# A change to a kernel

A Trainium2 kernel in raw Bass. Each change is traced through the code before it is run; then its result is given, and at the end why.

## The inputs

The reference program's inputs, by name, type and shape:

~~~text
x: float32 [64, 64, 1024]
cond_512: float32 [64, 128]
L0_cond_weights: float32 [4, 64, 64, 3]
L0_cond_biases: float32 [4, 64]
L0_cond_mod_w: float32 [4, 64, 128]
L0_cond_mod_b: float32 [4, 64]
L1_cond_weights: float32 [4, 64, 64, 3]
L1_cond_biases: float32 [4, 64]
L1_cond_mod_w: float32 [4, 64, 128]
L1_cond_mod_b: float32 [4, 64]
L2_cond_weights: float32 [4, 64, 64, 3]
L2_cond_biases: float32 [4, 64]
L2_cond_mod_w: float32 [4, 64, 128]
L2_cond_mod_b: float32 [4, 64]
L3_cond_weights: float32 [4, 64, 64, 3]
L3_cond_biases: float32 [4, 64]
L3_cond_mod_w: float32 [4, 64, 128]
L3_cond_mod_b: float32 [4, 64]
~~~

## The kernel

This version passes the check below. Parts that the changes do not touch are left out, as marked.

~~~python
from contextlib import ExitStack
import numpy as np
import concourse.bass as bass
from concourse import mybir
F32 = mybir.dt.float32
F32R = mybir.dt.float32r
ALU = mybir.AluOpType
ACT = mybir.ActivationFunctionType
IDENT = ACT.Identity
NB, C, L, SD = 64, 64, 1024, 128
NBLK, NLAY, K = 4, 4, 3
NL = NBLK * NLAY
SCALE = 1.0 / float(np.sqrt(C * K ** 2))
EPS = 1e-8
M = L // 2
XW = M + 1
ZPAD = 2
GS = 8
NG = NB // GS
NR = 3
QS = 4
STEPS = [(2 * (p // (2 * NBLK)) + p % 2, (p // 2) % NBLK) for p in range(NG * NBLK)]
NS = len(STEPS)
NN = NS * GS
NQ = NN // QS
# ... lines 26 to 32 stand in the diff
OFF_MW, OFF_W1T, OFF_W2, OFF_WT, OFF_W1N, OFF_W0 = 0, 256, 448, 704, 1280, 1472
PACK = OFF_WT
WALL = OFF_W0 + 4 * C
YT, OT, ST = 0, 8 * C, 17 * C
NSET = 6 * C
SMALL = NB + 2 * NL + 7 * K + 2 * 8 * K
LT = {0: 0, 2: 1, 3: 2}
NJ = 7
ALLBLUR = [1, 6, 15, 20, 15, 6, 1]
ZP, OP, VG, EP = 0, 2, 4, 6
def blur_table():
    t = np.zeros((2 * C, NJ * K), np.float32)
    for half in range(2):
# ... lines 46 to 55 left out
    for half in range(2):
# ... lines 57 to 68 left out
def build(nc, x, pack, taps, w3in, small, sets, out):
    ctx = ExitStack()
    with ctx:
# ... lines 72 to 76 left out
        pk = sb("pk", [128, NBLK, WALL])
        w3f = sb("w3f", [128, NBLK, 2, C])
        misc = sb("misc", [128, SMALL])
        beta = sb("beta", [128, NB])[:, :]
        w0h = sb("w0h", [128, NBLK, 4, C], F32R)
        w0l = sb("w0l", [128, NBLK, 4, C], F32R)
        w2h = sb("w2h", [128, NBLK, 4, C], F32R)
        w2l = sb("w2l", [128, NBLK, 4, C], F32R)
        w2d = sb("w2d", [128, NBLK, 4, C], F32R)
        rh = sb("rh", [128, NBLK, NJ, C], F32R)
        rl = sb("rl", [128, NBLK, NJ, C], F32R)
        w2dl = sb("w2dl", [128, NBLK, 4, C], F32R)
        rd = sb("rd", [128, NBLK, NJ - 1, C], F32R)
        rdl = sb("rdl", [128, NBLK, NJ - 1, C], F32R)
        names = ["S0", "T1", "bz", "bx", "E1", "E2", "D3", "ub", "sbb", "c3"]
        tab = {n: sb(f"t_{n}", [128, NBLK, NB]) for n in names}
# ... lines 93 to 96 left out
        zh = [sb(f"zh{i}", [128, M + 4], F32R) for i in range(2)]
        zl = [sb(f"zl{i}", [128, M + 4], F32R) for i in range(2)]
        w3q = sb("w3q", [128, 2, QS, C])
        w3h = sb("w3h", [128, 2, QS, C], F32R)
        w3l = sb("w3l", [128, QS, C], F32R)
# ... lines 102 to 105 left out
        gh = [sb(f"gh{i}", [128, QS // 2, 8, C], F32R) for i in range(3)]
        gl = [sb(f"gl{i}", [128, QS // 2, 8, C], F32R) for i in range(3)]
# ... lines 108 to 112 left out
        uq = sb("uq", [128, PS])
        oe = sb("oe", [128, PS, 2])
        en = sb("en", [128, 2, PS, 2])
        def xcols(lo, n):
            return X[:, 2 * GS:3 * GS, :].rearrange("p s m -> p (s m)")[:, lo:lo + n]
        LC = NLAY * C
        wsq = xcols(0, LC * K)[0:C].rearrange("p (l t c) -> p l t c", l=NLAY, t=K)
        wsum = wsq[:, :, 0, :]
        ssq = xcols(LC * K, LC)[0:C].rearrange("p (l b) -> p l b", l=NLAY)
        sall, dall, var, tmp = (xcols(LC * K + (1 + i) * LC, LC).rearrange("p (l b) -> p l b", l=NLAY) for i in range(4))
# ... lines 123 to 128 stand in the diff
        ecoef = misc[:, NB + 2 * NL + 7 * K:SMALL].rearrange("p (i j t) -> p i j t", i=2, t=K)
        mwT = pk[:, :, OFF_MW:OFF_W1T].rearrange("p k (l c) -> p k l c", l=NLAY)
        w1T = pk[:, :, OFF_W1T:OFF_W2].rearrange("p k (t c) -> p k t c", t=K)
        w2f = pk[:, :, OFF_W2:OFF_WT].rearrange("p k (j c) -> p k j c", j=4)
        wT2 = pk[:, :, OFF_WT:OFF_W1N].rearrange("p k (l t c) -> p k l t c", l=3, t=K)
        wT = wT2[0:C]
        w1n = pk[:, :, OFF_W1N:OFF_W0].rearrange("p k (t c) -> p k t c", t=K)
        w0f = pk[:, :, OFF_W0:WALL].rearrange("p k (j c) -> p k j c", j=4)
        yt = pk[:, :, YT:YT + 8 * C].rearrange("p k (j c) -> p k j c", j=8)
        ot = pk[:, :, OT:OT + 8 * C].rearrange("p k (j c) -> p k j c", j=8)
# ... lines 139 to 150 stand in the diff
            "dve_set", "chp"]}
        s_pack = [sem(f"s_pack{k}") for k in range(NBLK)]
        s_taps = [sem(f"s_taps{k}") for k in range(NBLK)]
# ... lines 154 to 157 left out
        def where(n):
            st, i = divmod(n, GS)
            g, k = STEPS[st]
            return st, k, g * GS + i, (g % NR) * GS + i
# ... lines 162 to 173 left out
        def v_at(n):
            q, i = divmod(n + V_LEAD, QS)
            return q if i == 0 and 0 <= q < NQ else None
        def g_at(n):
            q, i = divmod(n + G_LEAD, QS)
            return q if i == 0 and 0 <= q < NQ else None
# ... lines 180 to 182 left out
        def finished_at(n):
# ... lines 184 to 189 left out
            for j in range(GS):
                s2 = (n - max(j + 2, 4)) // GS
                if (n - max(j + 2, 4)) % GS == 0 and 0 <= s2 < NS and s2 % 2 == 1 and STEPS[s2][1] == NBLK - 1:
# ... lines 193 to 210 stand in the diff
            def load(b):
                p, use = pair_of(b)
                if use > 1:
# ... lines 214 to 220 stand in the diff
                p, use = pair_of(b)
# ... lines 222 to 237 stand in the diff
                if n < NN and loads_at(n) is not None:
                    load(loads_at(n))
            for b in range(NB - NR * GS, NB, 2):
                p, use = pair_of(b)
                sp.wait_ge(s_out[p], 32 * use)
        @block.tensor
        def _(pe):
# ... lines 245 to 249 left out
            def setup(k, stage):
                if stage == STYLE:
                    pe.wait_ge(s_pack[k], 16)
                    if k >= 2:
                        pe.wait_ge(s["ov"], k - 1)
                    for l in range(NLAY):
                        m = twice(l * NB, NB, mwT[:, k, l, :], styleT)
# ... lines 257 to 262 stand in the diff
                elif stage == BIAS_U:
                    pe.wait_ge(s["bv1"], k + 1)
                    if k >= 1:
# ... lines 266 to 273 left out
                elif stage == BIAS_S:
                    pe.wait_ge(s["bv2"], k + 1)
                    if k >= 1:
                        pe.wait_ge(s["ov"], k)
                    for t in range(K):
                        m = twice(512, NB, wT[:, k, LT[3], t, :], bv[:, 1, :], t == 0, t == K - 1)
# ... lines 280 to 287 stand in the diff
                return pe.matmul(out_ap, al, bh, start=False, stop=last, skip_group_check=True)
            def stacked(out_ap, ah, al, b, first, last):
                pe.matmul(out_ap, ah, b, start=first, stop=False, skip_group_check=True)
                return pe.matmul(out_ap, al, b, start=False, stop=last, skip_group_check=True)
            def conv0(n):
# ... lines 293 to 299 stand in the diff
                    w = slice(2 * d, 2 * d + 2)
                    m = products(ps[:, ZP + b, :], w0h[:, k, w, :], w0l[:, k, w, :],
                                 xh[b][:, d:d + M], xl[b][:, d:d + M], d == 0, d == 1)
                m.then_inc(s["conv0"], 1)
            def convg(n):
                q, i, b = n // QS, n % QS, n % 2
                pe.wait_ge(s["zlo"], n + 1)
                if i % 2 == 0:
                    pe.wait_ge(s["ghs"], 2 * q + 1 + i // 2)
                    pe.wait_ge(s["gl"], 2 * q + 1 + i // 2)
                if n >= 2:
                    pe.wait_ge(s["xnew"], n - 1)
                for j, d in enumerate((1, 0, -1, -2)):
                    c = slice(ZPAD + d, ZPAD + d + M)
                    m = products(ps[:, OP + b, :], gh[n // 2 % 3][:, n % 2, 2 * j:2 * j + 2, :], gl[n // 2 % 3][:, n % 2, 2 * j:2 * j + 2, :],
                                 zh[b][:, c], zl[b][:, c], j == 0, j == 3)
                m.then_inc(s["convg"], 1)
            def v_products(q):
# ... lines 318 to 323 stand in the diff
                b = ps[:, VG + 1, 0:QS * C].rearrange("p (s c) -> p s c", s=QS)
                for o, c, first in ((a[:, 0], slice(0, 2), True), (a[:, 1], slice(2, 4), False)):
                    products(o, w2h[:, k, c, :], w2l[:, k, c, :], w3h[:, 0], w3l[:, :, :], first, False)
                for o, c, first in ((a[:, 1], slice(0, 2), False), (b, slice(2, 4), True)):
                    m = stacked(o, w2d[:, k, c, :], w2dl[:, k, c, :], w3h[:, 1], first, True)
                m.then_inc(s["V"], 1)
            def g_products(q):
# ... lines 331 to 336 stand in the diff
                        for o in range(3):
                            if 4 * sg - 2 * o - 6 != 2 * jw - 8:
                                continue
                            sr = 3 - sg
                            bank, at = VG + sr // 2, (sr % 2) * QS * C
# ... lines 342 to 352 left out
            def edge(p, stage):
                k = STEPS[2 * p][1]
                started = min(NBLK, p + 2)
                if stage == 0:
                    pe.wait_ge(s["xg"], 2 * p + 2)
                    pe.wait_ge(s["sq"], started)
# ... lines 359 to 362 left out
                                      skip_group_check=True)
                    m.then_inc(s["zE"], 1)
# ... lines 365 to 371 stand in the diff
                        m = pe.matmul(o, yt[:, k, 2 * tile:2 * tile + 2, :], zv[:, :, :, at:at + 2], start=(tile < 2),
                                      stop=(tile >= 2), skip_group_check=True)
                    m.then_inc(s["yE"], 1)
                elif stage == 2:
                    pe.wait_ge(s["ye"], p + 1)
                    pe.wait_ge(s["bv2"], min(NBLK, p + 1))
# ... lines 378 to 380 left out
                    for d in range(K):
                        m = pe.matmul(o, st_[:, k, 2 * d:2 * d + 2, :], yv[:, :, :, d:d + 3], start=(d == 0),
                                      stop=(d == K - 1), skip_group_check=True)
# ... lines 384 to 398 stand in the diff
                if g_at(n) is not None:
                    g_products(g_at(n))
# ... lines 401 to 407 stand in the diff
                if v_at(n) is not None:
# ... lines 409 to 444 stand in the diff
                else:
                    act.wait_ge(s["xnew"], n - 2 * GS + 1)
                    act.wait_ge(s["eap"], applied(st - 2))
                if n >= 2:
                    act.wait_ge(s["conv0"], n - 1)
                act.activation(xh[n % 2][:, 0:XW], X[:, sl, :], ACT.Copy, scale=tab["S0"][:, k, b:b + 1]) \
                    .then_inc(s["xhi"], 1)
# ... lines 452 to 458 stand in the diff
                               bias=tab["bx"][:, k, b:b + 1]).then_inc(s["zhi"], 1)
            def xb(n):
                st, k, b, sl = where(n)
                act.wait_ge(s["xlo"], n + 1)
                act.wait_ge(s["xg"], st + 1)
                act.activation(X[:, sl, :], X[:, sl, :], IDENT, bias=Bk[:, NBLK, b:b + 1]).then_inc(s["xb"], 1)
            def w3hi(q):
                act.wait_ge(s["w3q"], q + 1)
                if q >= 1:
                    act.wait_ge(s["V"], q)
                act.activation(w3h[:, :, :, :], w3q[:, :, :, :], ACT.Copy).then_inc(s["w3h"], 1)
            def vhi(q):
                act.wait_ge(s["vf"], q + 1)
                if q >= 1:
                    act.wait_ge(s["G"], q)
                act.activation(vh[:, :, :, :], vf[:, :, :, :], ACT.Copy).then_inc(s["vh"], 1)
            def ghi(h):
                act.wait_ge(s["gp"], h // 2 + 1)
                if h >= 3:
                    act.wait_ge(s["convg"], 2 * (h - 2))
                src, dst = gp[:, 2 * (h % 2):2 * (h % 2) + 2, :, :], gh[h % 3]
# ... lines 480 to 503 stand in the diff
            chain = [0]
            def link(ins):
                chain[0] += 1
                ins.then_inc(s["dve_set"], 1)
                dve.wait_ge(s["dve_set"], chain[0])
# ... lines 509 to 557 stand in the diff
                        dve.tensor_copy(T["bx"], T["bz"])
                    dve.tensor_copy(bv[:, 0, :], T["ub"][0:C]).then_inc(s["bv1"], 1)
                elif stage in (R_TAP0, R_TAP1, R_TAP2):
# ... lines 561 to 564 left out
                    if t == 1:
                        link(dve.tensor_tensor(rf[0], rf[0], rf[1], ALU.add))
# ... lines 567 to 580 stand in the diff
                    ins.then_inc(s["rt"], 1)
                elif stage == BIAS_U:
# ... lines 583 to 585 left out
                    link(dve.tensor_tensor(bv[:, 1, :], fl[0:C, 0:NB], T["E2"][0:C], ALU.mult))
                    dve.tensor_tensor(bv[:, 1, :], bv[:, 1, :], T["sbb"][0:C], ALU.add).then_inc(s["bv2"], 1)
                elif stage == BIAS_S:
                    dve.wait_ge(s["bp2"], k + 1)
                    link(dve.tensor_tensor(T["c3"], fl[:, 512:512 + NB], T["D3"], ALU.mult))
                    link(dve.tensor_tensor(beta, T["c3"], ch(bi[3]), ALU.add))
                    link(dve.tensor_scalar(T["c3"], T["c3"], -1.0, None, ALU.mult))
# ... lines 593 to 601 stand in the diff
                dve.scalar_tensor_tensor(xl[n % 2][:, 0:XW], X[:, sl, :], tab["S0"][:, k, b:b + 1],
                                         xh[n % 2][:, 0:XW].bitcast(F32), ALU.mult, ALU.subtract).then_inc(s["xlo"], 1)
            def zlo(n):
                st, k, b, sl = where(n)
                dve.wait_ge(s["zhi"], n + 1)
                dve.scalar_tensor_tensor(zl[n % 2][:, ZPAD:ZPAD + M], ps[:, ZP + n % 2, :], tab["bx"][:, k, b:b + 1],
                                         zh[n % 2][:, ZPAD:ZPAD + M].bitcast(F32), ALU.add, ALU.subtract) \
                    .then_inc(s["zlo"], 1)
            def xnew(n):
                st, k, b, sl = where(n)
                dve.wait_ge(s["convg"], n + 1)
                dve.wait_ge(s["xg"], st + 1)
                if k == NBLK - 1:
                    dve.wait_ge(s["xb"], b + 1)
                dve.scalar_tensor_tensor(X[:, sl, 1:M], ps[:, OP + n % 2, 1:M], tab["D3"][:, k, b:b + 1], X[:, sl, 1:M],
                                         ALU.mult, ALU.add).then_inc(s["xnew"], 1)
            def vfull(q):
                st, k, b, sl = where(q * QS)
                dve.wait_ge(s["V"], q + 1)
                if q >= 1:
                    dve.wait_ge(s["vl"], q)
                e = tab["E1"][:, k, b:b + QS].unsqueeze(1).unsqueeze(3).broadcast_to([128, 3, QS, C])
                pv = ps[:, VG:VG + 2, :].rearrange("p k (o s c) -> p (k o) s c", s=QS, c=C)[:, 0:3]
                dve.tensor_tensor(vf[:, :, :, :], pv, e, ALU.mult).then_inc(s["vf"], 1)
            def vlo(q):
                dve.wait_ge(s["vh"], q + 1)
                hi = vh[:, :, :, :].bitcast(F32)
                dve.tensor_tensor(vh[C:128, 2], vf[0:C, 2], hi[0:C, 2], ALU.subtract)
                dve.tensor_tensor(vl[:, :, :, :], vf[:, 0:2], hi[:, 0:2], ALU.subtract).then_inc(s["vl"], 1)
            def gscale(q):
                st, k, b, sl = where(q * QS)
                dve.wait_ge(s["G"], q + 1)
                if q >= 1:
                    dve.wait_ge(s["ghs"], 2 * q)
                pg = ps[:, VG:VG + 2, :].rearrange("p k (o s c) -> p s (k o) c", s=QS, c=C)
                t1 = tab["T1"][:, k, b:b + QS].unsqueeze(2).unsqueeze(3).broadcast_to([128, QS, 4, C])
                dve.tensor_tensor(gp[:, :, :, :], pg, t1, ALU.mult).then_inc(s["gp"], 1)
            def glo(h):
                dve.wait_ge(s["gh"], h + 1)
                dst = gl[h % 3]
                dve.tensor_tensor(dst[:, :, 0:8:2, :], gp[:, 2 * (h % 2):2 * (h % 2) + 2, :, :],
                                  gh[h % 3][:, :, 0:8:2, :].bitcast(F32), ALU.subtract).then_inc(s["glr"], 1)
                dve.wait_ge(s["glr"], h + 1)
                dve.tensor_copy(dst[C:128, :, 1:8:2, :], dst[0:C, :, 0:8:2, :].bitcast(F32))
                dve.tensor_copy(dst[0:C, :, 1:6:2, :], dst[C:128, :, 2:8:2, :].bitcast(F32)).then_inc(s["gl"], 1)
            def edge(p, stage):
# ... lines 648 to 654 left out
                if stage == 0:
                    dve.wait_ge(s["zE"], p + 1)
                    dve.tensor_tensor(ze[:, :, 1:7], ps[:, EP, 0:PS * 6].rearrange("p (s c) -> p s c", s=PS),
                                      t("bz", 6), ALU.add).then_inc(s["zv"], 1)
                elif stage == 1:
                    dve.wait_ge(s["yE"], p + 1)
                    dve.tensor_tensor(ye[:, :, 1:9].rearrange("p s (q a) -> p s q a", a=2),
                                      ps[:, EP + 1, 0:PS * 8].rearrange("p (a s q) -> p s q a", a=2, s=PS),
                                      t("E1", 4, 2), ALU.mult).then_inc(s["yv"], 1)
                elif stage == 2:
                    dve.wait_ge(s["sE"], p + 1)
                    dve.tensor_tensor(se[:, :, 1:7], ps[:, EP, 0:PS * 6].rearrange("p (s c) -> p s c", s=PS),
                                      t("E2", 6), ALU.mult).then_inc(s["sv"], 1)
                else:
# ... lines 669 to 682 stand in the diff
                    setup(k, stage)
                if edge_at(n)[0] is not None:
                    edge(*edge_at(n))
# ... lines 686 to 699 stand in the diff
            def fence():
                for name, n in open_.items():
                    pool.wait_ge(s[name], n)
                open_.clear()
# ... lines 704 to 722 stand in the diff
            def w3lo(q):
                pool.wait_ge(s["w3h"], q + 1)
                fence()
# ... lines 726 to 743 stand in the diff
            def gather(st):
                g, k = STEPS[st]
# ... lines 746 to 750 left out
                pool.wait_ge(s["tabs"], k + 1)
# ... lines 752 to 758 left out
                sig(pool.tensor_scalar(uq[:, r], tab["ub"][:, k, b:b + GS], -0.125, None, ALU.mult))
# ... lines 760 to 766 left out
                sig(pool.tensor_tensor(xe[:, r], xe[:, r], tab["S0"][:, k, b:b + GS].unsqueeze(2).broadcast_to([128, GS, 8]),
                                       ALU.mult), "xg")
# ... lines 769 to 780 left out
                link(pool.tensor_tensor(yf, yf, tab["ub"][:, k, b:b + PS].unsqueeze(2).broadcast_to([128, PS, 8]), ALU.add))
# ... lines 782 to 789 left out
                sig(pool.tensor_tensor(sf, sf, tab["sbb"][:, k, b:b + PS].unsqueeze(2).broadcast_to([128, PS, 6]), ALU.add), "se")
# ... lines 791 to 808 left out
            def finish(n):
                st, k, b, sl = where(n)
                pool.wait_ge(s["xnew"], n + 1)
                ev = ends_of(st)[:, b % GS, :]
                fence()
# ... lines 814 to 827 stand in the diff
                    gather(st + 1)
# ... lines 829 to 841 stand in the diff
def kernel(**inputs):
    import concourse.bacc as bacc
# ... lines 844 to 854 left out
    pack = np.zeros((NBLK, 128, PACK), np.float32)
    taps = np.zeros((NBLK, 128, WALL - PACK), np.float32)
    sets = np.zeros((NBLK, 128, 6, C), np.float32)
    w3in = np.zeros((128, NBLK, 2, C), np.float32)
# ... lines 859 to 900 left out
~~~

## The check

Each version is built for the chip and then run in the instruction-level simulator with its race detector on. The run must end, and the outputs must be finite and agree with the reference within bounds. A version can fail by a data race, a semaphore race, a deadlock, NaN or inf, wrong values, a read of memory that it has not written, or a refusal by the build. The simulator fills memory that was never written with NaN and refuses most reads of bytes that still belong to an earlier tile.

## Change 1, to the kernel above

~~~diff
--- before.py
+++ after.py
@@ -26,7 +26,10 @@
 V_LEAD, G_LEAD = 7, 4
 EDGE_SLOTS = (3, 4, 6, 7)
 PS = 2 * GS
-BUILD_SLOTS = (12, 15)
+PARTS = (slice(2, 3), slice(0, 2), slice(3, 4))
+NPART = len(PARTS)
+BUILD = {12: ((0, 0), (0, 1)), 15: ((0, 2), (1, 0)), 16: ((1, 1),), 19: ((1, 2),)}
+BUILD_FIRST = {0: ((0, 0), (0, 1)), 1: ((0, 2),), 2: ((1, 0), (1, 1)), 3: ((1, 2),)}
 SQUARES, STYLE, DEMOD, NEWTON, TABLES, BIAS_U, BIAS_S, SPLIT_W, R_TAP0, R_TAP1, R_TAP2, SPLIT_R, RECIP = range(13)
 SETUP_SLOTS = {0: (SQUARES, R_TAP0), 1: (STYLE,), 2: (DEMOD,), 3: (RECIP, R_TAP1), 4: (NEWTON,), 6: (R_TAP2,), 7: (TABLES,),
                8: (SPLIT_W,), 9: (BIAS_U,), 10: (BIAS_S,), 11: (SPLIT_R,)}
@@ -123,6 +126,7 @@
         bv = xcols(LC * (K + 5), 3 * NB)[0:C].rearrange("p (i b) -> p i b", i=3)
         rf = [xcols(LC * (K + 6) + i * NJ * C, NJ * C).rearrange("p (j c) -> p j c", j=NJ) for i in range(2)]
         etmp = xcols(LC * (K + 6) + 2 * NJ * C, 8 * C).rearrange("p (j c) -> p j c", j=8)
+        rp = [rf[1], xcols(LC * (K + 6) + 2 * NJ * C, NJ * C).rearrange("p (j c) -> p j c", j=NJ)]
         styleT = misc[:, 0:NB]
         vec = misc[:, NB:NB + 2 * NL]
         coef = misc[:, NB + 2 * NL:NB + 2 * NL + 7 * K]
@@ -139,12 +143,12 @@
         st_ = pk[:, :, ST:ST + NSET].rearrange("p k (j c) -> p k j c", j=6)
         s = {n: sem(f"s_{n}") for n in [
             "c_small", "w3in",
-            "wh", "wl", "rf", "rhi", "rt", "wsq",
-            "Sp", "sq", "Dp", "var", "rcp", "sqrt",
+            "w2hi", "w0hi", "wl", "w2l", "w0l", "rp", "rf", "rhi", "rl", "rt", "wsq", "w2f", "wa", "w0f", "wb", "w3rest",
+            "ws", "Sp", "sq", "Dp", "var", "rcp", "sqrt", "e2", "warm",
             "bv1", "bp1", "bv2", "bp2", "tabs",
             "z0",
             "xhi", "xlo", "conv0", "zhi", "zlo", "convg", "xnew",
-            "xb", "oed", "et",
+            "xb", "oed", "ety", "eto",
             "w3q", "w3h", "w3l", "V", "vf", "vh", "vl", "G", "gp", "gh", "ghs", "glr", "gl",
             "xg", "zE", "zv", "ze", "yE", "yv", "ye", "sE", "sv", "se", "oE", "ov", "en",
             "eap",
@@ -193,18 +197,13 @@
                     done.append(s2 * GS + j)
             return done
         def setup_at(n):
-            if n < 0:
-                return 0, {FIRST: (BIAS_U,), FIRST + 1: (BIAS_S,)}.get(n, ())
-            k, i = n // (2 * GS) + 1, n % (2 * GS)
-            return (k, SETUP_SLOTS.get(i, ())) if 0 <= n and k < NBLK else (None, ())
+            k, i = n // PS + 1, n % PS
+            return (k, SETUP_SLOTS.get(i, ())) if k < NBLK else (None, ())
         def build_at(n):
-            if n == -1:
-                return 0, (0, 1)
-            k, i = n // PS + 1, n % PS
-            return (k, (BUILD_SLOTS.index(i),)) if n >= 0 and k < NBLK and i in BUILD_SLOTS else (None, ())
+            at = [(0, step) for step in BUILD_FIRST.get(n, ())]
+            return at + [(k, step) for k in range(1, NBLK) for step in BUILD.get(n - (k - 1) * PS, ())]
         def sets_at(n):
-            return n // PS if n >= 0 and n % PS == 0 and n // PS < NBLK else None
-        FIRST = -V_LEAD
+            return n // PS if n >= 0 and n % PS == 4 and n // PS < NBLK else None
         block = ctx.enter_context(nc.Block())
         @block.sync
         def _(sp):
@@ -214,7 +213,7 @@
                     sp.wait_ge(s_out[p], 32 * (use - 1))
                 elif b >= 2 * GS:
                     sp.wait_ge(s["tabs"], NBLK)
-                    sp.wait_ge(s["et"], NBLK)
+                    sp.wait_ge(s["eto"], NBLK)
                 sl = b % (NR * GS)
                 sp.dma_start(X[:, sl:sl + 2, :], x[b:b + 2].rearrange("b p m -> p b m")).then_inc(s_in[p], 16)
             def store(b):
@@ -222,16 +221,21 @@
                 sp.wait_ge(s["oed"], b + 1)
                 sp.dma_start(out[b], X[:, b % (NR * GS), :]).then_inc(s_out[p], 16)
             sp.dma_start(misc[:, :], small).then_inc(s["c_small"], 16)
-            sp.dma_start(pk[:, 0, PACK:WALL], taps[0]).then_inc(s_taps[0], 16)
-            for b in range(0, 2 * GS, 2):
+            sp.dma_start(pk[0:C, 0, OFF_WT:OFF_W1N], taps[0, 0:C, 0:OFF_W1N - OFF_WT]).then_inc(s["wa"], 16)
+            load(0)
+            sp.dma_start(pk[:, 0, OFF_W0:WALL], taps[0, :, OFF_W0 - PACK:]).then_inc(s["w0f"], 16)
+            sp.dma_start(pk[C:128, 0, OFF_WT:OFF_W1N], taps[0, C:128, 0:OFF_W1N - OFF_WT]).then_inc(s["wb"], 16)
+            sp.dma_start(pk[:, 0, OFF_W1N:OFF_W0], taps[0, :, OFF_W1N - PACK:OFF_W0 - PACK]).then_inc(s["wb"], 16)
+            for b in range(2, 2 * GS, 2):
                 load(b)
+            sp.dma_start(w3f[:, 1:, :, :].rearrange("p k j c -> p (k j c)"), w3in[:, 2 * C:]).then_inc(s["w3rest"], 16)
             for k in range(1, NBLK):
                 sp.dma_start(pk[:, k, 0:PACK], pack[k]).then_inc(s_pack[k], 16)
                 sp.dma_start(pk[:, k, PACK:WALL], taps[k]).then_inc(s_taps[k], 16)
             for n in range(NN + 2):
                 if n < NN and sets_at(n) is not None:
                     k = sets_at(n)
-                    sp.wait_ge(s["et"], k + 1)
+                    sp.wait_ge(s["eto"], k + 1)
                     sp.dma_start(pk[:, k, ST:ST + NSET], sets[k]).then_inc(s_sets[k], 16)
                 for m in finished_at(n):
                     store(where(m)[2])
@@ -257,6 +261,7 @@
                     m.then_inc(s["Sp"], 1)
                 elif stage == DEMOD:
                     pe.wait_ge(s["sq"], k + 1)
+                    pe.wait_ge(s["ws"], k + 1)
                     for l in range(NLAY):
                         m = twice(512 + l * NB, NB, wsum[:, 3 if l == 1 else LT[l], :], ssq[:, l, :])
                     m.then_inc(s["Dp"], 1)
@@ -280,8 +285,8 @@
                     m.then_inc(s["bp2"], 1)
             pe.wait_ge(s["c_small"], 16)
             setup(0, STYLE)
+            pe.wait_ge(s["wa"], 16)
             setup(0, DEMOD)
-            pe.wait_ge(s["z0"], 1)
             def products(out_ap, ah, al, bh, bl, first, last):
                 pe.matmul(out_ap, ah, bh, start=first, stop=False, skip_group_check=True)
                 pe.matmul(out_ap, ah, bl, start=False, stop=False, skip_group_check=True)
@@ -293,7 +298,7 @@
                 k, b = where(n)[1], n % 2
                 pe.wait_ge(s["xlo"], n + 1)
                 if n % GS == 0:
-                    pe.wait_ge(s["wl"], k + 1)
+                    pe.wait_ge(s["w0l"], k + 1)
                 if n >= 2:
                     pe.wait_ge(s["zlo"], n - 1)
                 for d in range(2):
@@ -318,6 +323,7 @@
                 k = STEPS[q * QS // GS][1]
                 pe.wait_ge(s["w3l"], q + 1)
                 pe.wait_ge(s["wl"], k + 1)
+                pe.wait_ge(s["w2l"], k + 1)
                 if q >= 1:
                     pe.wait_ge(s["gp"], q)
                 a = ps[:, VG, :].rearrange("p (o s c) -> p o s c", o=2, s=QS)
@@ -331,6 +337,7 @@
                 k = STEPS[q * QS // GS][1]
                 pe.wait_ge(s["vl"], q + 1)
                 pe.wait_ge(s["rt"], k + 1)
+                pe.wait_ge(s["rl"], k + 1)
                 seen = set()
                 for jw in range(NJ - 1):
                     for sg in range(4):
@@ -365,7 +372,7 @@
                 elif stage == 1:
                     pe.wait_ge(s["ze"], p + 1)
                     pe.wait_ge(s["var"], started)
-                    pe.wait_ge(s["et"], k + 1)
+                    pe.wait_ge(s["ety"], k + 1)
                     zv = ze[:, :, :].rearrange("p s (e c) -> p s e c", e=2)
                     for tile, ab, at in ((0, 0, 0), (2, 0, 1), (1, 1, 1), (3, 1, 2)):
                         o = ps[:, EP + 1, ab * PS * 4:(ab + 1) * PS * 4].rearrange("p (s e c) -> p s e c", s=PS, e=2)
@@ -384,15 +391,26 @@
                     m.then_inc(s["sE"], 1)
                 else:
                     pe.wait_ge(s["se"], p + 1)
+                    pe.wait_ge(s["eto"], k + 1)
                     o = ps[:, EP + 1, 0:PS * 2].rearrange("p (s e) -> p s e", s=PS)
                     sv_ = se[:, :, :].rearrange("p s (e c) -> p s e c", e=2)
                     for tile in range(4):
                         m = pe.matmul(o, ot[:, k, 2 * tile:2 * tile + 2, :], sv_[:, :, :, tile], start=(tile == 0),
                                       stop=(tile == 3), skip_group_check=True)
                     m.then_inc(s["oE"], 1)
-            for n in range(FIRST, NN):
-                if 0 < n + 1 < NN or n == -2:
-                    conv0(max(n + 1, 0))
+            v_products(0)
+            conv0(0)
+            conv0(1)
+            g_products(0)
+            setup(0, BIAS_U)
+            v_products(1)
+            setup(0, BIAS_S)
+            pe.wait_ge(s["z0"], 1)
+            for n in range(NN):
+                if n == 0:
+                    convg(n)
+                elif n + 1 < NN:
+                    conv0(n + 1)
                 k, stages = setup_at(n)
                 for stage in stages:
                     setup(k, stage)
@@ -401,7 +419,7 @@
                 st, stage = edge_at(n)
                 if st is not None and stage < 3:
                     edge(st, stage)
-                if n >= 0:
+                if n > 0:
                     convg(n)
                 if st is not None and stage == 3:
                     edge(st, stage)
@@ -409,36 +427,45 @@
                     v_products(v_at(n))
         @block.scalar
         def _(act):
-            act.dma_start(pk[:, 0, 0:PACK], pack[0]).then_inc(s_pack[0], 16)
-            act.dma_start(w3f[:, :, :, :].rearrange("p k j c -> p (k j c)"), w3in).then_inc(s["w3in"], 16)
+            act.dma_start(pk[:, 0, 0:OFF_W2], pack[0, :, 0:OFF_W2]).then_inc(s_pack[0], 16)
+            act.dma_start(pk[:, 0, OFF_W2:OFF_WT], pack[0, :, OFF_W2:OFF_WT]).then_inc(s["w2f"], 16)
+            act.dma_start(w3f[:, 0, :, :].rearrange("p j c -> p (j c)"), w3in[:, 0:2 * C]).then_inc(s["w3in"], 16)
+            def squares(k):
+                act.activation(wsq[:, 0:3], wT[:, k], ACT.Square)
+                if k == 0:
+                    act.wait_ge(s_pack[0], 16)
+                act.activation(wsq[:, 3], w1T[0:C, k], ACT.Square).then_inc(s["wsq"], 1)
+            def w2hi(k):
+                act.activation(w2h[:, k], w2f[:, k], ACT.Copy)
+                for h in range(2):
+                    ins = act.activation(w2d[h * C:(h + 1) * C, k], w2f[0:C, k], ACT.Copy)
+                ins.then_inc(s["w2hi"], 1)
+            def w0hi(k):
+                act.activation(w0h[:, k], w0f[:, k], ACT.Copy).then_inc(s["w0hi"], 1)
+            def rhi(k):
+                act.wait_ge(s["rf"], k + 1)
+                act.activation(rh[:, k, :, :], rf[0], ACT.Copy)
+                for h in range(2):
+                    ins = act.activation(rd[h * C:(h + 1) * C, k], rf[0][0:C, 1:NJ], ACT.Copy)
+                ins.then_inc(s["rhi"], 1)
+            def root(l, count):
+                act.wait_ge(s["rcp"], count)
+                act.activation(dall[:, l, :], tmp[:, l, :], ACT.Sqrt).then_inc(s["sqrt"], 1)
             def setup(k, stage):
                 if stage == SQUARES:
                     act.wait_ge(s_pack[k], 16)
                     act.wait_ge(s_taps[k], 16)
-                    if k >= 1:
-                        act.wait_ge(s["Dp"], k)
-                        act.activation(wsq[:, 3], w1T[0:C, k], ACT.Square)
-                        act.activation(wsq[:, 0:3], wT[:, k], ACT.Square).then_inc(s["wsq"], 1)
-                    act.activation(w2h[:, k], w2f[:, k], ACT.Copy)
-                    act.activation(w0h[:, k], w0f[:, k], ACT.Copy)
-                    for h in range(2):
-                        ins = act.activation(w2d[h * C:(h + 1) * C, k], w2f[0:C, k], ACT.Copy)
-                    ins.then_inc(s["wh"], 1)
+                    act.wait_ge(s["Dp"], k)
+                    squares(k)
+                    w2hi(k)
+                    w0hi(k)
+                elif stage == RECIP:
+                    root(slice(0, NLAY), k + NPART)
                 elif stage == SPLIT_W:
-                    act.wait_ge(s["rf"], k + 1)
-                    act.activation(rh[:, k, :, :], rf[0], ACT.Copy)
-                    for h in range(2):
-                        ins = act.activation(rd[h * C:(h + 1) * C, k], rf[0][0:C, 1:NJ], ACT.Copy)
-                    ins.then_inc(s["rhi"], 1)
-                elif stage == RECIP:
-                    act.wait_ge(s["rcp"], k + 1)
-                    act.activation(dall, tmp, ACT.Sqrt).then_inc(s["sqrt"], 1)
-            setup(0, SQUARES)
-            setup(0, RECIP)
-            act.wait_ge(s["z0"], 1)
+                    rhi(k)
             def xhi(n):
                 st, k, b, sl = where(n)
-                act.wait_ge(s["bv1"], k + 1)
+                act.wait_ge(s["sq"], k + 1)
                 if k == 0:
                     p, use = pair_of(b)
                     act.wait_ge(s_in[p], 16 * use)
@@ -452,7 +479,7 @@
             def zhi(n):
                 st, k, b, sl = where(n)
                 act.wait_ge(s["conv0"], n + 1)
-                act.wait_ge(s["tabs"], k + 1)
+                act.wait_ge(s["bv2" if k else "bv1"], k + 1)
                 if n >= 2:
                     act.wait_ge(s["convg"], n - 1)
                 act.activation(zh[n % 2][:, ZPAD:ZPAD + M], ps[:, ZP + n % 2, :], IDENT,
@@ -480,24 +507,44 @@
                 act.activation(dst[:, :, 0:8:2, :], src, ACT.Copy).then_inc(s["gh"], 1)
                 act.activation(dst[C:128, :, 1:8:2, :], src[0:C], ACT.Copy)
                 act.activation(dst[0:C, :, 1:6:2, :], src[C:128, :, 1:4, :], ACT.Copy).then_inc(s["ghs"], 1)
+            act.wait_ge(s["warm"], 1)
+            act.activation(uq[:, :], uq[:, :], ACT.Sqrt)
+            act.wait_ge(s["wa"], 16)
+            squares(0)
+            act.wait_ge(s["w2f"], 16)
+            w2hi(0)
+            root(PARTS[0], 1)
+            rhi(0)
+            act.wait_ge(s["w0f"], 16)
+            w0hi(0)
             w3hi(0)
-            setup(0, SPLIT_W)
-            for n in range(FIRST, NN):
-                if 0 <= n + 2 < NN:
+            xhi(0)
+            root(PARTS[1], 2)
+            root(PARTS[2], 3)
+            vhi(0)
+            xhi(1)
+            act.wait_ge(s["z0"], 1)
+            zhi(0)
+            w3hi(1)
+            ghi(0)
+            ghi(1)
+            vhi(1)
+            for n in range(NN):
+                if n + 2 < NN:
                     xhi(n + 2)
-                if 0 <= n + 1 < NN:
+                if n + 1 < NN:
                     zhi(n + 1)
                 for half in range(2):
-                    if g_at(n - 1 - half) is not None:
+                    if n - 1 - half >= 0 and g_at(n - 1 - half) is not None:
                         ghi(2 * g_at(n - 1 - half) + half)
-                if v_at(n - 1) is not None:
+                if n >= 1 and v_at(n - 1) is not None:
                     vhi(v_at(n - 1))
                 k, stages = setup_at(n)
                 for stage in stages:
                     setup(k, stage)
-                if v_at(n + 1) is not None and v_at(n + 1) > 0:
+                if v_at(n + 1) is not None:
                     w3hi(v_at(n + 1))
-                if n >= 0 and where(n)[1] == NBLK - 1:
+                if where(n)[1] == NBLK - 1:
                     xb(n)
         @block.vector
         def _(dve):
@@ -509,49 +556,48 @@
             def bc(a, n):
                 return a.unsqueeze(2).broadcast_to([a.shape[0], a.shape[1], n])
             fl = ps[:, EP:EP + 2, :].rearrange("p k n -> p (k n)")
+            def recip(l, count):
+                dve.wait_ge(s["var"], max(1, count - NPART + 1))
+                dve.reciprocal(tmp[:, l, :], var[:, l, :]).then_inc(s["rcp"], 1)
+            def newton(l, count):
+                dve.wait_ge(s["sqrt"], count)
+                a, b, c = tmp[:, l, :], dall[:, l, :], var[:, l, :]
+                link(dve.scalar_tensor_tensor(a, b, -0.5 * SCALE, b, ALU.mult, ALU.mult))
+                link(dve.tensor_tensor(a, a, c, ALU.mult))
+                link(dve.scalar_tensor_tensor(b, a, 1.5 * SCALE, b, ALU.add, ALU.mult))
             def setup(k, stage):
                 T = {n: t[:, k, :] for n, t in tab.items()}
                 mb, bi = vec[:, 4 * k:4 * k + 4], [vec[:, NL + 4 * k + l:NL + 4 * k + l + 1] for l in range(NLAY)]
                 def ch(a):
                     return a.broadcast_to([128, NB])
                 if stage == SQUARES:
-                    if k >= 1:
-                        dve.wait_ge(s["wsq"], k)
-                    else:
-                        dve.wait_ge(s_taps[k], 16)
-                        dve.wait_ge(s_pack[k], 16)
-                        dve.tensor_tensor(wsq[:, 0:3], wT[:, k], wT[:, k], ALU.mult)
-                        link(dve.tensor_tensor(wsq[:, 3], w1T[0:C, k], w1T[0:C, k], ALU.mult))
+                    dve.wait_ge(s["wsq"], k + 1)
                     link(dve.tensor_tensor(wsum, wsq[:, :, 0, :], wsq[:, :, 1, :], ALU.add))
-                    link(dve.tensor_tensor(wsum, wsum, wsq[:, :, 2, :], ALU.add))
+                    dve.tensor_tensor(wsum, wsum, wsq[:, :, 2, :], ALU.add).then_inc(s["ws"], 1)
                 elif stage == STYLE:
                     dve.wait_ge(s["Sp"], k + 1)
                     link(dve.tensor_tensor(sall, fl[:, 0:4 * NB].rearrange("p (l b) -> p l b", l=NLAY), bc(mb, NB), ALU.add))
+                    dve.tensor_copy(T["S0"], sall[:, 0, :])
                     dve.tensor_tensor(ssq, sall[0:C], sall[0:C], ALU.mult).then_inc(s["sq"], 1)
                 elif stage == DEMOD:
                     dve.wait_ge(s["Dp"], k + 1)
                     dve.tensor_scalar(var, fl[:, 512:512 + 4 * NB].rearrange("p (l b) -> p l b", l=NLAY),
                                       SCALE * SCALE, EPS, ALU.mult, ALU.add).then_inc(s["var"], 1)
                 elif stage == RECIP:
-                    dve.wait_ge(s["var"], k + 1)
-                    dve.reciprocal(tmp, var).then_inc(s["rcp"], 1)
+                    recip(slice(0, NLAY), k + NPART)
                 elif stage == NEWTON:
-                    dve.wait_ge(s["sqrt"], k + 1)
-                    link(dve.tensor_tensor(tmp, dall, dall, ALU.mult))
-                    link(dve.tensor_tensor(tmp, tmp, var, ALU.mult))
-                    link(dve.tensor_scalar(tmp, tmp, -0.5 * SCALE, 1.5 * SCALE, ALU.mult, ALU.add))
-                    link(dve.tensor_tensor(dall, dall, tmp, ALU.mult))
+                    newton(slice(0, NLAY), k + NPART)
+                    dve.tensor_tensor(T["E2"], sall[:, 3, :], dall[:, 2, :], ALU.mult).then_inc(s["e2"], 1)
                 elif stage == TABLES:
-                    dve.scalar_tensor_tensor(tmp[:, 0, :], var[:, 0, :], 1.0 / (SCALE * SCALE), dall[:, 0, :],
-                                             ALU.mult, ALU.mult)
-                    dve.tensor_copy(T["S0"], sall[:, 0, :])
+                    link(dve.scalar_tensor_tensor(tmp[:, 0, :], var[:, 0, :], 1.0 / (SCALE * SCALE), dall[:, 0, :],
+                                                  ALU.mult, ALU.mult))
                     dve.tensor_tensor(T["T1"], dall[:, 0, :], dall[:, 1, :], ALU.mult)
-                    dve.tensor_tensor(T["E1"], sall[:, 2, :], sall[:, 1, :], ALU.mult)
-                    dve.tensor_tensor(T["E2"], sall[:, 3, :], dall[:, 2, :], ALU.mult)
+                    if k >= 1:
+                        dve.tensor_tensor(T["E1"], sall[:, 2, :], sall[:, 1, :], ALU.mult)
+                    link(dve.tensor_tensor(T["bz"], tmp[:, 0, :], ch(bi[0]), ALU.mult))
                     dve.tensor_copy(T["D3"], dall[:, 3, :])
-                    dve.scalar_tensor_tensor(T["ub"], sall[:, 2, :], 2.0, ch(bi[1]), ALU.mult, ALU.mult)
-                    link(dve.tensor_tensor(T["sbb"], sall[:, 3, :], ch(bi[2]), ALU.mult))
-                    link(dve.tensor_tensor(T["bz"], tmp[:, 0, :], ch(bi[0]), ALU.mult))
+                    link(dve.scalar_tensor_tensor(T["ub"], sall[:, 2, :], 2.0, ch(bi[1]), ALU.mult, ALU.mult))
+                    dve.tensor_tensor(T["sbb"], sall[:, 3, :], ch(bi[2]), ALU.mult)
                     if k >= 1:
                         dve.tensor_tensor(bv[:, 2, :], sall[0:C, 0, :], Bk[0:C, k, :], ALU.mult)
                     else:
@@ -567,14 +613,18 @@
                     elif t == 2:
                         dve.tensor_tensor(rf[0], rf[0], rf[1], ALU.add).then_inc(s["rf"], 1)
                 elif stage == SPLIT_W:
-                    dve.wait_ge(s["wh"], k + 1)
-                    dve.tensor_tensor(w2l[:, k], w2f[:, k], w2h[:, k].bitcast(F32), ALU.subtract)
+                    dve.wait_ge(s["w2hi"], k + 1)
+                    if k >= 1:
+                        dve.wait_ge(s["w0hi"], k + 1)
+                        dve.tensor_tensor(w0l[:, k], w0f[:, k], w0h[:, k].bitcast(F32), ALU.subtract).then_inc(s["w0l"], 1)
+                        dve.tensor_tensor(w2l[:, k], w2f[:, k], w2h[:, k].bitcast(F32), ALU.subtract).then_inc(s["w2l"], 1)
                     for h in range(2):
-                        dve.tensor_tensor(w2dl[h * C:(h + 1) * C, k], w2f[0:C, k], w2h[0:C, k].bitcast(F32), ALU.subtract)
-                    dve.tensor_tensor(w0l[:, k], w0f[:, k], w0h[:, k].bitcast(F32), ALU.subtract).then_inc(s["wl"], 1)
+                        ins = dve.tensor_tensor(w2dl[h * C:(h + 1) * C, k], w2f[0:C, k], w2h[0:C, k].bitcast(F32), ALU.subtract)
+                    ins.then_inc(s["wl"], 1)
                 elif stage == SPLIT_R:
                     dve.wait_ge(s["rhi"], k + 1)
-                    dve.tensor_tensor(rl[:, k, :, :], rf[0], rh[:, k, :, :].bitcast(F32), ALU.subtract)
+                    if k >= 1:
+                        dve.tensor_tensor(rl[:, k, :, :], rf[0], rh[:, k, :, :].bitcast(F32), ALU.subtract).then_inc(s["rl"], 1)
                     for h in range(2):
                         ins = dve.tensor_tensor(rdl[h * C:(h + 1) * C, k], rf[0][0:C, 1:NJ],
                                                 rh[0:C, k, 1:NJ].bitcast(F32), ALU.subtract)
@@ -593,9 +643,7 @@
                     dve.tensor_tensor(Bk[:, k + 1, :], Bk[:, k, :], beta, ALU.add).then_inc(s["tabs"], 1)
             link(dve.memset(Bk[:, 0, :], 0.0))
             dve.wait_ge(s["c_small"], 16)
-            for stage in (SQUARES, STYLE, R_TAP0, DEMOD, RECIP, SPLIT_W, R_TAP1, NEWTON, TABLES, R_TAP2, SPLIT_R):
-                setup(0, stage)
-            dve.wait_ge(s["z0"], 1)
+            dve.wait_ge(s_pack[0], 16)
             def xlo(n):
                 st, k, b, sl = where(n)
                 dve.wait_ge(s["xhi"], n + 1)
@@ -669,14 +717,63 @@
                     dve.wait_ge(s["oE"], p + 1)
                     dve.tensor_tensor(oe[:, :, :], ps[:, EP + 1, 0:PS * 2].rearrange("p (s e) -> p s e", s=PS),
                                       t("D3", 2), ALU.mult).then_inc(s["ov"], 1)
-            for n in range(FIRST, NN):
-                if 0 <= n + 2 < NN:
+            def w3first():
+                dve.wait_ge(s["e2"], 1)
+                dve.wait_ge(s["w3in"], 16)
+                e = tab["E2"][:, 0, 0:QS].unsqueeze(1).unsqueeze(3).broadcast_to([128, 2, QS, C])
+                w = w3f[:, 0, :, :].unsqueeze(2).broadcast_to([128, 2, QS, C])
+                dve.tensor_tensor(w3q[:, :, :, :], w, e, ALU.mult).then_inc(s["w3q"], 1)
+            def w3first_low():
+                dve.wait_ge(s["w3h"], 1)
+                hi = w3h[:, :, :, :].bitcast(F32)
+                dve.tensor_tensor(w3h[C:128, 1], w3q[C:128, 1], hi[C:128, 1], ALU.subtract)
+                dve.tensor_tensor(w3l[:, :, :], w3q[:, 0], hi[:, 0], ALU.subtract).then_inc(s["w3l"], 1)
+            def rsum_first():
+                dve.wait_ge(s["rp"], 2)
+                for i in range(2):
+                    ins = dve.tensor_tensor(rf[0], rf[0], rp[i], ALU.add)
+                    if i == 0:
+                        link(ins)
+                ins.then_inc(s["rf"], 1)
+            setup(0, R_TAP0)
+            setup(0, STYLE)
+            setup(0, SQUARES)
+            rsum_first()
+            setup(0, DEMOD)
+            recip(PARTS[0], 1)
+            newton(PARTS[0], 1)
+            dve.tensor_tensor(tab["E2"][:, 0, :], sall[:, 3, :], dall[:, 2, :], ALU.mult).then_inc(s["e2"], 1)
+            w3first()
+            setup(0, SPLIT_W)
+            w3first_low()
+            xlo(0)
+            link(dve.tensor_tensor(tab["E1"][:, 0, :], sall[:, 2, :], sall[:, 1, :], ALU.mult))
+            recip(PARTS[1], 2)
+            recip(PARTS[2], 2)
+            vfull(0)
+            setup(0, SPLIT_R)
+            vlo(0)
+            newton(PARTS[1], 2)
+            newton(PARTS[2], 3)
+            setup(0, TABLES)
+            xlo(1)
+            dve.wait_ge(s["z0"], 1)
+            zlo(0)
+            gscale(0)
+            setup(0, BIAS_U)
+            glo(0)
+            setup(0, BIAS_S)
+            vfull(1)
+            glo(1)
+            vlo(1)
+            for n in range(NN):
+                if n + 2 < NN:
                     xlo(n + 2)
                 if n >= 1:
                     xnew(n - 1)
-                if 0 <= n + 1 < NN:
+                if n + 1 < NN:
                     zlo(n + 1)
-                if v_at(n - 1) is not None:
+                if n >= 1 and v_at(n - 1) is not None:
                     vlo(v_at(n - 1))
                 k, stages = setup_at(n)
                 for stage in stages:
@@ -686,14 +783,14 @@
                 if v_at(n) is not None:
                     vfull(v_at(n))
                 for half in range(2):
-                    if g_at(n - 1 - half) is not None:
+                    if n - 1 - half >= 0 and g_at(n - 1 - half) is not None:
                         glo(2 * g_at(n - 1 - half) + half)
                 if g_at(n) is not None:
                     gscale(g_at(n))
             xnew(NN - 1)
         @block.gpsimd
         def _(pool):
-            counts, open_ = {}, {}
+            counts, open_ = {"w3q": 1, "w3l": 1}, {}
             def sig(ins, name="chp", by=1):
                 ins.then_inc(s[name], by)
                 counts[name] = open_[name] = counts.get(name, 0) + by
@@ -704,19 +801,35 @@
             def link(ins):
                 sig(ins)
                 fence()
+            def pads(a, cols):
+                link(pool.memset(a[:, cols].bitcast(F32), 0.0))
+            sig(pool.memset(uq[:, :], 0.0), "warm")
+            for a in (zh[0], zh[1], zl[0], zl[1]):
+                for cols in (slice(0, ZPAD), slice(ZPAD + M, ZPAD + M + 2)):
+                    pads(a, cols)
+            pool.wait_ge(s["c_small"], 16)
+            pool.wait_ge(s_pack[0], 16)
+            for t in (1, 2):
+                w = w1T[:, 0, t, :].unsqueeze(1).broadcast_to([128, NJ, C])
+                c = coef.rearrange("p (j t) -> p j t", t=K)[:, :, t].unsqueeze(2).broadcast_to([128, NJ, C])
+                sig(pool.tensor_tensor(rp[t - 1], w, c, ALU.mult), "rp")
+            pool.wait_ge(s["w2hi"], 1)
+            sig(pool.tensor_tensor(w2l[:, 0], w2f[:, 0], w2h[:, 0].bitcast(F32), ALU.subtract), "w2l")
+            pool.wait_ge(s["w0hi"], 1)
+            sig(pool.tensor_tensor(w0l[:, 0], w0f[:, 0], w0h[:, 0].bitcast(F32), ALU.subtract), "w0l")
+            for a in gh + gl:
+                link(pool.memset(a[0:C, :, 7, :].bitcast(F32), 0.0))
+            pool.wait_ge(s["rhi"], 1)
+            sig(pool.tensor_tensor(rl[:, 0, :, :], rf[0], rh[:, 0, :, :].bitcast(F32), ALU.subtract), "rl")
             for a in (xe, ze, ye, se):
                 link(pool.memset(a[:, :, :], 0.0))
-            for a in (zh[0], zh[1], zl[0], zl[1]):
-                link(pool.memset(a[:, :].bitcast(F32), 0.0))
-            for a in gh + gl:
-                link(pool.memset(a[0:C, :, 7, :].bitcast(F32), 0.0))
             sig(pool.memset(en[:, :, :, :], 0.0), "z0")
             def w3s(q):
                 st, k, b, sl = where(q * QS)
-                pool.wait_ge(s["bv1"], k + 1)
-                pool.wait_ge(s["w3in"], 16)
-                if q >= 1:
-                    pool.wait_ge(s["V"], q)
+                pool.wait_ge(s["e2"], k + 1)
+                if k >= 1:
+                    pool.wait_ge(s["w3rest"], 16)
+                pool.wait_ge(s["V"], q)
                 e = tab["E2"][:, k, b:b + QS].unsqueeze(1).unsqueeze(3).broadcast_to([128, 2, QS, C])
                 w = w3f[:, k, :, :].unsqueeze(2).broadcast_to([128, 2, QS, C])
                 sig(pool.tensor_tensor(w3q[:, :, :, :], w, e, ALU.mult), "w3q")
@@ -726,18 +839,23 @@
                 hi = w3h[:, :, :, :].bitcast(F32)
                 link(pool.tensor_tensor(w3h[C:128, 1], w3q[C:128, 1], hi[C:128, 1], ALU.subtract))
                 sig(pool.tensor_tensor(w3l[:, :, :], w3q[:, 0], hi[:, 0], ALU.subtract), "w3l")
-            def build(k, i):
-                pool.wait_ge(s["rt"], k + 1)
-                pool.wait_ge(s["wl"], k + 1)
-                pool.wait_ge(s["bp2"], k + 1)
+            def build(k, i, t):
+                if t == 0:
+                    if k == 0:
+                        pool.wait_ge(s["wb"], 32)
+                        pool.wait_ge(s["wa"], 16)
+                    pool.wait_ge(s["rt"], k + 1)
+                    pool.wait_ge(s["rl"], k + 1)
+                    pool.wait_ge(s["wl"], k + 1)
+                    pool.wait_ge(s["w2l"], k + 1)
+                    pool.wait_ge(s["bp2"], k + 1)
                 dst, src = ((yt[:, k], w1n[:, k]), (ot[:, k], wT2[:, k, LT[3]]))[i]
-                for t in range(K):
-                    w = src[:, t, :].unsqueeze(1).broadcast_to([128, 8, C])
-                    c = ecoef[:, i, :, t].unsqueeze(2).broadcast_to([128, 8, C])
-                    link(pool.tensor_tensor(etmp if t else dst, w, c, ALU.mult))
-                    if t:
-                        sig(pool.tensor_tensor(dst, dst, etmp, ALU.add), "et" if i == 1 and t == K - 1 else "chp")
-                        fence()
+                w = src[:, t, :].unsqueeze(1).broadcast_to([128, 8, C])
+                c = ecoef[:, i, :, t].unsqueeze(2).broadcast_to([128, 8, C])
+                link(pool.tensor_tensor(etmp if t else dst, w, c, ALU.mult))
+                if t:
+                    sig(pool.tensor_tensor(dst, dst, etmp, ALU.add), ("ety", "eto")[i] if t == K - 1 else "chp")
+                    fence()
             def x_ends(st):
                 g, k = STEPS[st]
                 return X[:, (g % NR) * GS:(g % NR + 1) * GS, :]
@@ -814,14 +932,14 @@
                 sig(pool.tensor_copy(X[C:128, sl, 0:M:M - 1], ev[C:128]))
                 sig(pool.tensor_copy(X[0:C, sl, 1:M + 1:M - 1], ev[0:C]), "oed")
                 fence()
-            w3s(0)
-            w3lo(0)
-            for n in range(FIRST, NN):
+            w3s(1)
+            w3lo(1)
+            gather(0)
+            w3s(2)
+            for n in range(NN):
                 st, i = divmod(n, GS)
                 for m in finished_at(n):
                     finish(m)
-                if n == -2:
-                    gather(0)
                 if n >= 1 and n % GS == 1 and st >= 1 and STEPS[st - 1][1] < NBLK - 1:
                     edge_apply(st - 1)
                 if n >= 0 and i == 2 and st + 1 < NS:
@@ -829,13 +947,12 @@
                 if edge_at(n)[0] is not None:
                     p, stage = edge_at(n)
                     (edge_z, edge_y, edge_s, edge_o)[stage](p)
-                if v_at(n + 1) is not None and v_at(n + 1) > 0:
+                if v_at(n + 1) is not None:
                     w3lo(v_at(n + 1))
-                if v_at(n + 2) is not None and v_at(n + 2) > 0:
+                if v_at(n + 2) is not None:
                     w3s(v_at(n + 2))
-                k, parts = build_at(n)
-                for part in parts:
-                    build(k, part)
+                for k, (tile, t) in build_at(n):
+                    build(k, tile, t)
             for n in (NN, NN + 1):
                 for m in finished_at(n):
                     finish(m)
~~~

### Trace

1. Hunks, in order.
- Constants: `PARTS` splits the four layers as 2 / 0:2 / 3; `BUILD` and `BUILD_FIRST` replace `BUILD_SLOTS`.
- `rp[0]` is `rf[1]`; `rp[1]` starts where `etmp` starts.
- Semaphores: `wh` becomes `w2hi`, `w0hi`; `w2l`, `w0l`, `rl` split off; `et` becomes `ety`, `eto`; new `rp, w2f, wa, w0f, wb, w3rest, ws, e2, warm`.
- Slots: no negative n; sets move from n%16==0 to 4.
- SP: block 0 taps in four pieces, the rest of w3 separate.
- PE: prologue written out; new waits `wa, ws, w0l, w2l, rl, ety, eto`.
- ScalarE: helpers, warm Sqrt on `uq`, prologue, earlier table waits.
- VectorE: partial reciprocal and Newton, first w3 product, prologue.
- GpSimd: pads only, `rp`, `w2l`, `w0l`, `rl` for block 0, per-tap `build`.

2. Do the DMA pieces cover `pk[:, 0]`? Pack gives 0:448 and 448:704. Taps give 704:1280 on partitions 0:64 (`wa`) and 64:128 (`wb`), 1280:1472 (`wb`), then `w0f` to the end. All covered. `wb` has two DMAs; the only wait is for 32, both complete, which matches the Trainium skill's DMA page: only the full count means landed. ScalarE's `squares(0)` waits `wa`, then `s_pack[0]` before `w1T`; `w2hi(0)` follows `w2f`; `w0hi(0)` follows `w0f`. `w3in[:, 2 * C:]` is 384 columns for 3*2*64, given the flat source the old DMA needed.

3. Does the scratch fit? `rp[1]` begins at 256*9+896 = 3200 and ends at 3648; `etmp` ends at 3712, below 8*513 = 4104. Can `etmp` overwrite `rp[1]` early? `rsum_first` reads it, then `rf`, `rhi`, `rt`; `build` waits `rt`. Closed.

4. Prologue, traced for a cycle. VectorE: R_TAP0, STYLE (`Sp` from PE), SQUARES (`wsq`, needing `wa`, pack and `warm`), `rsum_first` (`rp` 2 from GpSimd, needing only small and pack), DEMOD (`Dp`; PE needs `sq`, `ws`). `recip(PARTS[0],1)` gives `rcp` 1; ScalarE, after `w2hi(0)`, gives `sqrt` 1; Newton, `e2` 1, `w3q` 1. ScalarE continues `rhi(0)` (`rf` 1), `w0hi(0)`, `w3hi(0)`. `w3first_low` gives `w3l` 1. GpSimd has `w2l` after `w2hi`, so `v_products(0)` runs. ScalarE runs `xhi(0)`, VectorE `xlo(0)`, then `rcp` 2 and 3; `vfull(0)` on V 1; ScalarE reaches `vhi(0)` after both roots, so `vlo(0)` proceeds.

5. Continuing: PE's `conv0(1)` needs `xlo` 2. ScalarE issues `xhi(1)` after `vhi(0)`, and VectorE's `xlo(1)` precedes any wait on G. `g_products(0)` then has `vl`, `rt`, `rl` at 1. `zhi(0)` has `conv0` 1, `bv1` 1, `z0`. GpSimd's `z0` needs nothing later than `rhi`. BIAS_U gives `bv2`; `v_products(1)` needs `w3l` 2, from `w3s(1)` (`e2` 1, V 1), `w3hi(1)`, `w3lo(1)`; all precede `gather(0)`, whose `tabs` wait needs BIAS_S(0). `vfull(1)`, `glo(1)`, `vlo(1)` then close on V 2, `gh` 2, `vh` 2. No cycle.

6. Loop hand-over. `v_at` gives q=2 at n=1, 3 at n=5; `g_at` gives q=1 at n=0. The prologue did V 0, 1 and G 0. `w3s(2)` would fall at n=-1 and is placed after `gather(0)`; `w3lo(2)` is at n=0. PE does `convg(0)` at n=0, `conv0(2)` at n=1; `conv0(0)` and `(1)` are done. Middle, block 1 at n=16: NEWTON n=4, `w3s(4)` n=7, SPLIT_W n=8, `v_products(4)` n=9, SPLIT_R n=11, `g_products(4)` n=12. Each producer is earlier. Counts for k=3: `rcp`, `sqrt` reach 6, and `k + NPART` is 6.

7. Two engines now increment one semaphore: can a wait be met by the wrong one? `w3q`: VectorE makes 1; GpSimd starts at counts 1 and makes 2 only after V 1, which follows `w3l` 1. `w3l` 2 follows `w3h` 2, itself after V 1. `w2l` and `rl` pass from GpSimd to VectorE through V and G, which `vfull(0)` and `gscale(0)` wait for; `w0l` through `conv0` and `zhi` before `zlo(0)`. Ordered throughout.

8. Is `rf[0]` overwritten while GpSimd reads it for `rl[:, 0]`? Block 1's R_TAP0 comes after `gscale(0)` (G 1), and `g_products(0)` waits `rl` 1. That read is finished.

9. Table reads moved earlier. `xhi` waits `sq`; `S0` is copied just before the `sq` instruction on the same engine. For block 0 `zhi` waits `bv1`, after the `bx` copy; `bz` was linked. For blocks 1 to 3 it waits `bv2`; lines 583 to 585 are left out, so the `bx` write there is not visible, though `bv2` is the last increment of BIAS_U. `ub` is linked before its copy into `bv`; `sbb` is read after a link in BIAS_U. `E1` for block 0 is linked before `vfull(0)`, `T1` by the `bz` link. Newton's algebra is unchanged: (a + 1.5 SCALE)*b with a = -0.5 SCALE b² var.

10. Are unwritten pads read? `convg` reads columns 0 to 514 (d=1 starts at 3 and ends before 515); pads cover 0:2 and 514:516, `zhi` and `zlo` cover 2:514. PE waits `z0` before `convg(0)`, ScalarE before `zhi(0)`, VectorE before `zlo(0)`. `uq` is zeroed before the Sqrt by `warm`; `gather` rewrites it after `tabs`.

11. `build` writes `yt` over columns 0:512 and `ot` over 512:1024, where mw, w1T, w2f and wT lie. Its t=0 waits `rt`, `wl`, `w2l`, `bp2` close every reader; for block 0 `wb`, `wa` cover the sources. `sets` overwrites 1088:1472, exactly the sources, after `eto`. `ety` for block 0 comes at n=1, `eto` at n=3, for block 3 at n=47 and 51. SP's sets at n=52 follow. PE's `edge` stage 3 has its own `eto` wait.

12. Can SP's later `sets` stall behind a load waiting for `eto` 4? That would need a load of sample 16 to be scheduled by n=35; `loads_at` is left out. The slot is wanted only around n=58 and the wait already required the last `et`, formerly at n=47. Nothing printed shows such an early load.

13. PSUM: STYLE(1) writes EP after BIAS_S(0) on PE waited `bv2`; DEMOD(1) writes EP+1 after `sq` 2, which VectorE issues after reading in BIAS_S(0). `edge` stage 0 waits `sq` 2, stage 1 `var` 2. `v_products(1)` waits `gp` 1. No two engines meet in a bank.

14. The riskiest new access is GpSimd's read of `rf[0]` for `rl`, closed by `pe.wait_ge(s["rl"], k + 1)` ahead of `gscale(0)`. The remaining doubt is in unseen lines, chiefly `loads_at` and BIAS_U. The forecast is that the version passes.

Verdict before the run: it passes the check (chance of passing: 80 in 100).

### Result

The version passed the check.

## Why change 1 passed

A near version failed with a data race:

~~~text
RaceCondition: Single-core race (core 0)
READ(t_E1) without proper synchronization with prior op WRITE(t_E1) which is DVE instruction #22, but this READ is only synchronized with DVE instructions through #20.
Prior Instruction I-12894 : DVE TensorTensor out=[dt.float32@t_E1_set:[[256, 128], [1, 64]]] in=[dt.float32@X_set+9360:[[12312, 128], [1, 64]], dt.float32@X_set+9296:[[12312, 128], [1, 64]]] op=AluOpType.mult 
Current Instruction I-12900 : DVE TensorTensor wait:S[s_V]>=1 out=[dt.float32@vf_set:[[768, 128], [1, 768]]] in=[dt.float32@ps_set+2048:[[4096, 128], [1, 768]], dt.float32@t_E1_set:[[256, 128], [0, 3], [1, 4], [0, 64]]] op=AluOpType.mult  update:S[s_vf]++1
~~~

From that version to this one:

~~~diff
--- before.py
+++ after.py
@@ -748,5 +748,5 @@
             w3first_low()
             xlo(0)
-            dve.tensor_tensor(tab["E1"][:, 0, :], sall[:, 2, :], sall[:, 1, :], ALU.mult)
+            link(dve.tensor_tensor(tab["E1"][:, 0, :], sall[:, 2, :], sall[:, 1, :], ALU.mult))
             recip(PARTS[1], 2)
             recip(PARTS[2], 2)
~~~

The change takes block 0's `E1` out of `TABLES` (now `if k >= 1`) and writes it in the VectorE prologue, before `vfull(0)` reads `tab["E1"]`. Both run on VectorE. `vfull(0)` waits on `V`. `v_products(0)` waits `w3l`, which `w3first_low()` raises before `E1` is written, so `V` covers only earlier VectorE work.

The near version's message shows this. I-12894 writes `t_E1` as DVE instruction #22; I-12900 reads it with `wait:S[s_V]>=1` and is "only synchronized with DVE instructions through #20". #20 is likely the `w3l` instruction: `xlo(0)` stands between it and `E1`. The differing line adds `link(...)`, whose increment and `dve.wait_ge(s["dve_set"], chain[0])` close the pair. In the earlier kernel `E1` was written in `TABLES`, with linked `sbb` and `bz` after it.

The rule that decides comes from the message: program order on VectorE does not order a read after a write. The Trainium skill's VectorE page likewise says the DRAIN does not make this safe. It also measured that one intervening DVE op removes its stale cases, and two `recip` calls intervene here, so harm from the near version on a chip is unsettled (not run).

The trace in hindsight. The forecast was right. Step 9 decided it: "`E1` for block 0 is linked before `vfull(0)`" names the very link the near version lacked, though step 14 ranked the `rl` read as riskier. Step 5 is false in "`z0` needs nothing later than `rhi`": GpSimd also waits `w0hi` before `z0`, and ScalarE issues `w0hi(0)` after `rhi(0)`; no cycle follows. Steps 9 and 12 rested on left-out lines, BIAS_U and `loads_at`. The pass settles both doubts for the simulator only.

To carry over. When a table write is moved out of a linked sequence to just before a reader on the same VectorE queue, check that the reader's semaphore chain starts after the write, or that the write carries its own wait.
